# A change to a kernel

A Trainium2 kernel in raw Bass for eight cores. Each change is traced through the code before it is run; then its result is given, and at the end why.

## The inputs

From the reference program:

~~~python
kernel_name = 'mk_seq_preln_d1_jaxref_1024_3f63fe'
def setup_inputs(seed: int = 0):
    np.random.seed(seed)
    _w = jnp.asarray
    def _L0_attn_setup():
        import jax, jax.numpy as jnp
        import numpy as np
        N_HEAD = 16
        HEAD_DIM = 64
        N_LATENTS = N_HEAD // 2
        PAGE_SIZE = 16
        ROPE_THETA = 10000.0
        def _apply_rope(x, theta=ROPE_THETA):
            B, H, T, D = x.shape
            pos = jnp.arange(T, dtype=jnp.float32)
            freqs = 1.0 / theta ** (jnp.arange(0, D, 2, dtype=jnp.float32) / D)
            ang = pos[:, None] * freqs[None, :]
            cos, sin = (jnp.cos(ang), jnp.sin(ang))
            xr = x.reshape(B, H, T, D // 2, 2)
            x0, x1 = (xr[..., 0], xr[..., 1])
            out = jnp.stack([x0 * cos - x1 * sin, x0 * sin + x1 * cos], axis=-1)
            return out.reshape(B, H, T, D)
        key = jax.random.key(seed)
        ks = jax.random.split(key, 9)
        B, T, C, D = (1, 2048, 1024, HEAD_DIM)
        L = N_LATENTS
        x = jax.random.normal(ks[0], (B, T, C), dtype=jnp.float32)
        w = lambda k, shp: jax.random.normal(k, shp, dtype=jnp.float32) * 0.02
        return {'x': x, 'Wq': w(ks[1], (C, C)), 'Wk': w(ks[2], (C, C)), 'Wv': w(ks[3], (C, C)), 'lat_k': jax.random.normal(ks[4], (1, L, D), dtype=jnp.float32) / np.sqrt(D), 'lat_v': jax.random.normal(ks[5], (1, L, D), dtype=jnp.float32) / np.sqrt(D), 'W_lk': w(ks[6], (D, C)), 'W_lv': w(ks[7], (D, C)), 'W_out': w(ks[8], (C, C))}
    _L0_attn_in = _L0_attn_setup()
    def _L0_ffn_setup():
        import jax, jax.numpy as jnp
        import numpy as np
        E = 8
        TOP_K = 2
        D = 1024
        H = 2 * D
        key = jax.random.key(seed)
        k0, k1, k2, k3, k4 = jax.random.split(key, 5)
        scale = 0.02
        x = jax.random.normal(k0, (4, 2048, D), dtype=jnp.float32)
        Wg = jax.random.normal(k1, (D, E), dtype=jnp.float32) * scale
        W1 = jax.random.normal(k2, (E, D, H), dtype=jnp.float32) * scale
        W2 = jax.random.normal(k3, (E, D, H), dtype=jnp.float32) * scale
        W3 = jax.random.normal(k4, (E, H, D), dtype=jnp.float32) * scale
        return {'x': x, 'Wg': Wg, 'W1': W1, 'W2': W2, 'W3': W3}
    _L0_ffn_in = _L0_ffn_setup()
    _d = {
        "L0_attn_x": _L0_attn_in["x"],
        "L0_attn_Wq": _L0_attn_in["Wq"],
        "L0_attn_Wk": _L0_attn_in["Wk"],
        "L0_attn_Wv": _L0_attn_in["Wv"],
        "L0_attn_lat_k": _L0_attn_in["lat_k"],
        "L0_attn_lat_v": _L0_attn_in["lat_v"],
        "L0_attn_W_lk": _L0_attn_in["W_lk"],
        "L0_attn_W_lv": _L0_attn_in["W_lv"],
        "L0_attn_W_out": _L0_attn_in["W_out"],
        "L0_ffn_Wg": _L0_ffn_in["Wg"],
        "L0_ffn_W1": _L0_ffn_in["W1"],
        "L0_ffn_W2": _L0_ffn_in["W2"],
        "L0_ffn_W3": _L0_ffn_in["W3"],
    }
    _x0 = _d["L0_attn_x"]
    _d["L0_attn_x"] = jax.random.normal(jax.random.fold_in(jax.random.key(seed), 1), (2, 8192, 1024), dtype=_x0.dtype)
    del _x0
    return _d
~~~

## The kernel

This version passes the check below. Parts that the changes do not touch are left out, as marked.

~~~python
import numpy as np
import ml_dtypes
import concourse.bass as bass
import concourse.mybir as mybir
from concourse import bacc
from concourse.bass_utils import run_bass_kernel_spmd
F32 = mybir.dt.float32
BF16 = mybir.dt.bfloat16
I32 = mybir.dt.int32
U32 = mybir.dt.uint32
AF = mybir.ActivationFunctionType
ALU = mybir.AluOpType
AX = mybir.AxisListType
B = 2
DM = 1024
NCH = 8
NPAIR = 8
# ... lines 18 to 20 left out
NEXP = 8
NFC = 16
# ... lines 23 to 26 left out
OWN = 2048
NBLK = 16
NTILE = 4
# ... lines 30 to 35 left out
NWR = 14
NPIECE = 24 * NEXP
# ... lines 38 to 51 left out
    kind, i, p, kb = UNITS[u]
    return 0 if kind == "lat" or kb < 16 * i else 128 * ((kb - 16 * i) // 4)
def seg_of(u):
    kind, i, p, kb = UNITS[u]
    return SEGN[i, p, kb // 8]
def reckon():
    job = {}
    def put(item, engine, ns, *after):
        job[item] = (engine, ns, after)
# ... lines 61 to 107 left out
    for i in range(4):
# ... lines 109 to 120 left out
        for a in ts:
            vv(a, 1)
# ... lines 123 to 129 stand in the diff
            io, po, jo = SEGS[s - NKV]
            old = [(("A", NUMBER["key", io, po, 8 * jo + 6]), 0)]
        need = [(("KS", 2 * j + n, p // 2), 3000) for n in range(2)]
        need += [(("VS", 2 * j + n, p // 4), 3000) for n in range(2)]
        put(("SL", s), "SP", 120, *old, *need)
# ... lines 135 to 141 left out
    before = [None, None]
    for u, (kind, i, p, kb) in enumerate(UNITS):
# ... lines 144 to 179 left out
    for b in range(NBLK):
        i, tb = divmod(b, 4)
        put(("XR", b), "SP", 60, *([(("XM", b - 2), 0), (("X2S", b - 2), 4000)] if b >= 2 else [(("NM", 4), 0)]))
        for hf in range(2):
            fill("OP", (b, hf), 1740, ("OE", b, hf), "DVE", 700, (("WO",), 14000),
                 *[((("NM", 8 * i + p)), 120) for p in range(NPAIR)], more=[(("XR", b), land)])
# ... lines 186 to 192 stand in the diff
        fill("RK", (b,), 150, ("PO", b), "DVE", 4500, (("TP", b), 120), more=[(("GE", b), 150)])
        put(("SC", b), "POOL", 2500, (("PO", b), 150))
    last = [((k, a, 3, 1), 0) for a in range(12, 16) for k in ("KP+", "VP+")] + [(("QP+", 3, 3, 1), 0)]
    for n in range(NWR):
        put(("PL", n), "POOL", 1100, *last)
# ... lines 198 to 208 left out
    at = {x: 0.0 for x in job}
# ... lines 210 to 291 left out
def heapq_pop(heap):
    top = heap[0]
    x = heap.pop()
    if heap:
        heap[0] = x
        n = 0
        while True:
# ... lines 299 to 303 left out
            if heap[n][:2] <= heap[m][:2]:
                break
# ... lines 306 to 324 stand in the diff
    order, _, _ = reckon()
    nth = {}
# ... lines 327 to 351 left out
    def inp(name, shape, dt=F32):
        return nc.dram_tensor(name, shape, dt, kind="ExternalInput").ap()
# ... lines 354 to 361 left out
    latk = inp("latk", [64, NLAT])
    latv = inp("latv", [64, 32])
    wg = inp("wg", [128, NCH * NEXP])
    wuvy = inp("wuvy", [NPIECE, 128, 2048])
    ctab = inp("ctab", [128, T], BF16)
# ... lines 367 to 380 stand in the diff
    def sb(name, shape, dt, at=None):
        size = int(np.prod(shape[1:])) * (2 if dt == BF16 else 4)
        size = -(-size // 32) * 32
        off = place[0] if at is None else at
        if at is None:
            place[0] += size
# ... lines 387 to 409 stand in the diff
    st6 = sb("st6", [128, 2, 6], F32)
    st62 = sb("st62", [128, 2, 6], F32)
# ... lines 412 to 421 left out
    eq = sb("eq", [128, 2, 2, NEXP], F32)
    selb = sb("selb", [128, 2, NEXP], BF16)
    dif = sb("dif", [128, 2, 2], F32)
    exg = sb("exg", [128, 2, 1], F32)
# ... lines 426 to 432 stand in the diff
    wx_sb = sb("wx_sb", [128, NCH, DM], BF16)
    wv_sb = sb("wv_sb", [128, NCH, DM], BF16)
    wq_sb = wx_sb
    wo_sb = sb("wo_sb", [128, NCH, DM], BF16)
# ... lines 437 to 444 left out
    xs = sb("xs", [128, 2, DM], F32)
    qsl = sb("qsl", [128, NQS, TT], BF16)
    attnb = sb("attnb", [128, NAT, TT], BF16)
# ... lines 448 to 458 stand in the diff
    latv_sb = sb("latv_sb", [64, 32], BF16, at=x2at + 4160)
    ring = sb("ring", [128, NWR, 16, 128], BF16, at=base)
    at = base + NWR * 4096
    xtm = sb("xtm", [128, NCH, 4, TT], BF16, at=at)
    hat = at + 32768
    hid = sb("hid", [128, NFC, 2, 2, TT], BF16, at=hat)
# ... lines 465 to 472 stand in the diff
        return pF[:, bank_of[x], :]
    def second(x):
# ... lines 475 to 477 left out
    with nc.Block() as blk:
        @blk.sync
        def _(sp):
# ... lines 481 to 486 stand in the diff
                    m = x[1]
                    if m >= 2:
                        sp.wait_ge(S["d_stat"], nth["ST", m - 2])
                    sp.dma_start(out=xs[:, m % 2, :], in_=xr[128 * m:128 * (m + 1), :]).then_inc(S[f"ld_s{m % 2}"], 16)
                elif kind == "CL":
                    a = x[1]
                    if a >= NXB:
                        sp.wait_ge(S["d_k"], nth["KE", a - NXB, 3, 1])
# ... lines 495 to 505 stand in the diff
                    if s >= NKV:
                        io, po, jo = SEGS[s - NKV]
# ... lines 508 to 523 left out
                elif kind == "XR":
                    b = x[1]
                    if b >= 2:
                        sp.wait_ge(S["d_xn"], nth["XM", b - 2])
                        sp.wait_ge(S[f"st_x{b % 2}"], 16 * (b // 2))
                    else:
                        sp.wait_ge(S["d_lv"], 2)
                    sp.dma_start(out=x2[:, b % 2, :], in_=xr[TT * b:TT * b + 128, :]).then_inc(S[f"ld_r{b % 2}"], 16)
# ... lines 532 to 579 stand in the diff
                        a = x[1]
                        if a >= NXB:
# ... lines 582 to 613 left out
                                    in_=vsb[:, n % 2, :, :, :].rearrange("p r k c -> p r (k c)")).then_inc(S[f"st_v{n % 2}"], 16)
                    elif kind == "SC":
# ... lines 616 to 625 stand in the diff
                            g.wait_ge(S["p_q"], 4 * 2 * NTILE)
# ... lines 627 to 648 stand in the diff
                old = bank_before[x]
                if old is None:
# ... lines 651 to 672 left out
                elif kind == "LG":
                    pe.wait_ge(S["d_top"], nth["TP", *key])
# ... lines 675 to 681 stand in the diff
                if begins:
                    bank_free(x)
# ... lines 684 to 812 left out
                elif kind in ("OP", "OP+"):
# ... lines 814 to 816 left out
                    if kind == "OP":
                        pe.wait_ge(S["ld_wo"], 16)
                        pe.wait_ge(S["d_nrm"], nth["NM", 8 * i + 7])
# ... lines 820 to 822 left out
                    if kind == "OP+":
                        m.then_inc(S["p_o"], 1)
                elif kind == "TR":
                    b = x[1]
                    pe.wait_ge(S["d_xn"], nth["XM", b])
# ... lines 828 to 835 left out
                elif kind == "RK":
                    b = x[1]
                    pe.wait_ge(S["d_top"], nth["TP", b])
                    if b:
                        pe.wait_ge(S["d_pos"], nth["PO", b - 1])
                    pe.matmul(fbank(x)[:, 0:NEXP], tri_b, selb[:, b % 2, :], start=True, stop=False)
# ... lines 842 to 847 stand in the diff
                    pe.wait_ge(S["d_xe"], n - 1)
                for kc in range(NCH):
                    m = pe.transpose(ps[2][:, n % 2, :].bitcast(BF16)[:, 128 * kc:128 * (kc + 1)], xrow[:, n % 3, 128 * kc:128 * (kc + 1)], ident_b)
                m.then_inc(S["p_xt"], 1)
            def rows_out(y):
                pe.wait_ge(S["a_ye"], y + 1)
                if y >= 2:
                    pe.wait_ge(S["d_yt"], y - 1)
# ... lines 856 to 858 left out
                m.then_inc(S["p_yt"], 1)
# ... lines 860 to 864 left out
            pe.wait_ge(S["d_m"], 1)
            for e in range(NEXP):
                pe.reg_load(many, mreg[0:1, e:e + 1])
                pe.move_shape([extent], [((one, many), (one, one), (one, one), (one, one))])
                pe.wait_ge(S["d_xe"], 16 * (e + 1))
                for c in range(NFC):
                    piece = 24 * e + c
                    for h in range(2):
                        v = 32 * e + 2 * c + h
                        if h == 0:
                            pe.wait_ge(W[piece % NWR], 16 * (piece // NWR + 1))
                        if e and v == 32 * e:
                            pe.wait_ge(S["a_ye"], 16 * e - 1)
                        elif e and v == 32 * e + 1:
                            rows_out(16 * e - 1)
                            pe.wait_ge(S["d_yt"], 16 * e)
                        if v >= 2:
                            pe.wait_ge(S["a_si"], v - 1)
# ... lines 883 to 887 left out
                        if e and v == 32 * e:
                            pe.wait_ge(S["a_ye"], 16 * e)
                        if v >= 2:
                            pe.wait_ge(S["d_h"], v - 1)
# ... lines 892 to 895 left out
                        m.then_inc(S["p_uv"], 1)
                pe.wait_ge(S["d_h"], 32 * (e + 1))
                for c in range(NCH):
                    piece = 24 * e + 16 + c
                    pe.wait_ge(W[piece % NWR], 16 * (piece // NWR + 1))
                    for h in range(2):
                        y = 16 * e + 2 * c + h
                        if y >= 2:
                            pe.wait_ge(S["a_ye"], y - 1)
# ... lines 905 to 909 left out
                        m.then_inc(S["p_y"], 1)
# ... lines 911 to 916 left out
        def _(a):
# ... lines 918 to 920 left out
            for x in order["ACT"]:
# ... lines 922 to 958 left out
                elif kind == "NR":
                    P = x[1]
                    a.wait_ge(S["p_n"], nth["N", P])
                    if P >= 2:
                        a.wait_ge(S["d_nrm"], nth["NM", P - 2])
# ... lines 964 to 967 left out
                elif kind == "R2":
                    b = x[1]
                    a.wait_ge(S["d_st2"], nth["XN", b])
                    if b >= 2:
                        a.wait_ge(S["d_xn"], nth["XM", b - 2])
# ... lines 973 to 977 left out
                elif kind == "GE":
                    b = x[1]
                    a.wait_ge(S["d_top"], nth["TP", b])
                    a.activation(exg[:, b % 2, :], dif[:, b % 2, 0:1], AF.Exp).then_inc(S["a_gate"], 1)
            a.preload_act_table_set("silu_and_others")
            for e in range(NEXP):
                for v in range(32 * e, 32 * (e + 1)):
                    c, h = divmod(v - 32 * e, 2)
                    a.wait_ge(S["p_uv"], v + 1)
                    a.activation(hid[:, c, h, :, :], ps[2 * (v % 2)][:, :, :], AF.Silu).then_inc(S["a_si"], 1)
                for y in range(16 * e, 16 * (e + 1)):
                    a.wait_ge(S["p_y"], y + 1)
                    if y >= 3:
                        a.wait_ge(S["p_yt"], y - 2)
                    a.copy(ytm[:, y % 3, :, :], ps[y % 2][:, :, :]).then_inc(S["a_ye"], 1)
        @blk.vector
# ... lines 994 to 1000 stand in the diff
                    v.wait_ge(S["p_lk"], 1)
                    v.tensor_copy(lk_sb[:, :, 0:8], fbank(("LK",))[:, 0:64].rearrange("p (r c) -> p r c", c=8)).then_inc(S["d_lk"], 1)
# ... lines 1003 to 1008 left out
                elif kind == "CE":
# ... lines 1010 to 1012 left out
                    v.tensor_tensor(part, part, fbank(("CM", w, hf)).unsqueeze(1).broadcast_to([128, NCH, 512]), ALU.subtract).then_inc(S["d_cm"], 1)
                elif kind == "ST":
# ... lines 1015 to 1021 left out
                    v.bn_stats(st6[:, 1, :], xs[:, m % 2, 512:1024]).then_inc(S["d_x"], 1)
                    done += 1
                    v.wait_ge(S["d_x"], done)
                    v.bn_aggr(mv[:, t % NXB, b, :], st6[:, :, :]).then_inc(S["d_stat"], 1)
                elif kind == "RBE":
# ... lines 1027 to 1030 left out
                    v.tensor_tensor(part, part, fbank(("RB", t)).unsqueeze(1).broadcast_to([128, 2, TT]), ALU.mult).then_inc(S["d_tab"], 1)
                elif kind in ("KE", "QE"):
# ... lines 1033 to 1047 left out
                    if s == 0:
# ... lines 1049 to 1052 left out
                        v.tensor_tensor(d3, got, si, ALU.mult).then_inc(sem, 1)
                    else:
                        v.tensor_tensor(d2, got, si, ALU.mult)
                        v.tensor_tensor(d4, got, co, ALU.mult).then_inc(S["d_x"], 1)
                        done += 1
                        v.wait_ge(S["d_x"], done)
# ... lines 1059 to 1061 left out
                        v.tensor_tensor(rot_sb[:, n % 2, 1, :], tmp[:, 2, :], tmp[:, 3, :], ALU.add).then_inc(sem, 1)
                elif kind == "VE":
# ... lines 1064 to 1069 left out
                    v.tensor_single_scalar(vsb[:, n % 2, :, tb, :], fbank(("VP", t, tb, hf)).rearrange("p (r c) -> p r c", c=128),
                                           rate[:, t % NXB, tb:tb + 1], ALU.mult).then_inc(S["d_v"], 1)
                elif kind == "M":
# ... lines 1073 to 1077 left out
                    v.tensor_tensor(part, part, mask_sb[:, (kb + h) % 4, :].unsqueeze(1).broadcast_to([128, 2, 128]), ALU.mult).then_inc(S["d_mask"], 1)
                elif kind == "AC":
# ... lines 1080 to 1082 left out
                    if P >= 2:
                        v.wait_ge(S["p_n"], nth["N", P - 2])
                        v.wait_ge(S["d_nrm"], nth["NM", P - 2])
                    v.tensor_copy(denb[:, P % 2, :], pA[:, 1, :])
                    v.tensor_copy(avf[:, P % 2, :], pA[:, 0, :]).then_inc(S["d_acc"], 1)
                elif kind == "NM":
# ... lines 1089 to 1091 left out
                    if P >= NAT:
                        io, po = divmod(P - NAT, NPAIR)
                        v.wait_ge(S["p_o"], max(nth["OP+", 4 * io + n, hf] for n in range(4) for hf in range(2)))
                    v.tensor_tensor(attnb[:, P % NAT, :], avf[:, P % 2, :], inv[:, P % 2, :], ALU.mult).then_inc(S["d_nrm"], 1)
                elif kind == "OE":
                    b, hf = x[1:]
                    v.wait_ge(S["p_o"], nth["OP+", b, hf])
                    v.wait_ge(S[f"ld_r{b % 2}"], 16 * (b // 2 + 1))
                    part = x2[:, b % 2, 512 * hf:512 * (hf + 1)]
                    v.tensor_tensor(part, part, fbank(("OP", b, hf)), ALU.add).then_inc(S["d_o"], 1)
                elif kind == "XN":
                    b = x[1]
                    v.wait_ge(S["d_o"], nth["OE", b, 1])
                    if b >= 2:
                        v.wait_ge(S["d_xn"], nth["XM", b - 2])
                    ge(v, S["d_st2"], nth[x] - 1)
                    v.bn_stats(st62[:, 0, :], x2[:, b % 2, 0:512])
                    v.bn_stats(st62[:, 1, :], x2[:, b % 2, 512:1024]).then_inc(S["d_x"], 1)
                    done += 1
                    v.wait_ge(S["d_x"], done)
                    v.bn_aggr(mv2[:, b % 2, :], st62[:, :, :]).then_inc(S["d_st2"], 1)
                elif kind == "XM":
                    b = x[1]
# ... lines 1115 to 1130 stand in the diff
                    b = x[1]
                    w = b % 2
                    v.wait_ge(S["p_l"], nth["LG", b])
                    if b >= 2:
                        v.wait_ge(S["d_pos"], nth["PO", b - 2])
                    v.tensor_copy(lgt[:, w, :], fbank(("LG", b))[:, 0:NEXP]).then_inc(S["d_x"], 1)
                    v.wait_ge(S["d_x"], done + 1)
                    v.max(top8[:, w, :], lgt[:, w, :]).then_inc(S["d_x"], 1)
                    v.wait_ge(S["d_x"], done + 2)
                    v.max_index(idx8[:, w, :], top8[:, w, :], lgt[:, w, :])
                    v.tensor_tensor(dif[:, w, 0:1], top8[:, w, 1:2], top8[:, w, 0:1], ALU.subtract).then_inc(S["d_x"], 1)
                    v.wait_ge(S["d_x"], done + 3)
                    v.tensor_copy(idxf[:, w, :], idx8[:, w, 0:2]).then_inc(S["d_x"], 1)
                    v.wait_ge(S["d_x"], done + 4)
                    for r in range(2):
                        m = v.tensor_single_scalar(eq[:, w, r, :], iota8, idxf[:, w, r:r + 1], ALU.is_equal)
                    m.then_inc(S["d_x"], 1)
                    v.wait_ge(S["d_x"], done + 5)
                    done += 5
                    v.tensor_tensor(selb[:, w, :], eq[:, w, 0, :], eq[:, w, 1, :], ALU.add).then_inc(S["d_top"], 1)
                elif kind == "PO":
# ... lines 1152 to 1156 left out
                    ge(v, S["d_pos"], nth[x] - 1)
                    v.tensor_tensor(rk_sb[:, :], fbank(("RK", b))[:, 0:NEXP], e2048, ALU.add)
# ... lines 1159 to 1180 stand in the diff
            v.wait_ge(S["d_x"], done + 1)
            v.tensor_copy(mreg[:, :], cntf[:, :]).then_inc(S["d_x"], 1)
            v.wait_ge(S["d_x"], done + 2)
# ... lines 1184 to 1209 stand in the diff
                for u in range(32 * e, 32 * (e + 1)):
                    c, h = divmod(u - 32 * e, 2)
                    v.wait_ge(S["a_si"], u + 1)
                    part = hid[:, c, h, :, :]
# ... lines 1214 to 1233 stand in the diff
    om = 10000.0 ** (-half.astype(np.float64) / 32.0)
    blocks = []
    for n in range(16):
        own = [q] + [r for r in range(4) if r != q]
        blocks += [4 * n + r for r in own]
# ... lines 1239 to 1246 left out
    cst = np.zeros((128, 5, 128), np.float32)
    cst[:, 0, :] = np.eye(128)
    cst[:, 1, :] = 1.0
    cst[:, 2, :] = (s < t)
# ... lines 1251 to 1261 stand in the diff
    w = np.asarray(w, dtype=np.float32)
    return np.ascontiguousarray(w.reshape(-1, 128, w.shape[1]).transpose(1, 0, 2)).reshape(128, -1)
def make_in_maps(x, Wq, Wk, Wv, lat_k, lat_v, W_lk, W_lv, W_out, Wg, W1, W2, W3):
    col = np.array([(4 * g + j) * 64 + 2 * i + s for g in range(4) for s in range(2) for j in range(4) for i in range(32)])
    pair = np.array([h * 64 + 2 * i + s for h in range(16) for s in range(2) for i in range(32)])
# ... lines 1267 to 1282 left out
    for c in range(8):
        b, q = c // 4, c % 4
        tok, ctab, stab, masks, cst, csf = host_constants(q)
# ... lines 1286 to 1306 left out
~~~

## The check

Each version is built for the chip and then run in the instruction-level simulator with its race detector on. The run must end, and the outputs must be finite and agree with the reference within bounds. A version can fail by a data race, a semaphore race, a deadlock, NaN or inf, wrong values, a read of memory that it has not written, or a refusal by the build. The simulator fills memory that was never written with NaN and refuses most reads of bytes that still belong to an earlier tile.

## Change 1, to the kernel above

~~~diff
--- before.py
+++ after.py
@@ -123,7 +123,6 @@
         for a in ts:
             kq(a, 3)
         qq(i, 3)
-    put(("ZF",), "SP", 1000, (("SL", 1), 0))
     for s, (i, p, j) in enumerate(SEGS):
         old = []
         if s >= NKV:
@@ -186,7 +185,8 @@
         put(("XN", b), "DVE", 1700, (("OE", b, 1), 0))
         put(("X2S", b), "SP", 60, (("OE", b, 1), 150))
         put(("R2", b), "ACT", 600, (("XN", b), 150))
-        put(("XM", b), "DVE", 800, (("R2", b), 150), *([(("SC", b - 2), 5000)] if b >= 2 else []))
+        put(("XM", b), "DVE", 800, (("R2", b), 150), *([(("XB", b - 2), 4000)] if b >= 2 else []))
+        put(("XB", b), "SP", 60, (("XM", b), 150))
         fill("TR", (b,), 480, ("TE", b), "DVE", 800, (("XM", b), 120))
         fill("LG", (b,), 450, ("TP", b), "DVE", 2500, (("TE", b), 120))
         put(("GE", b), "ACT", 250, (("TP", b), 150))
@@ -306,19 +306,20 @@
             heap[n], heap[m] = heap[m], heap[n]
             n = m
     return top
+LAST = [0, 4, 8, 12] + [n for n in range(16) if n % 4]
 def ge(eng, sem, value):
     if value > 0:
         eng.wait_ge(sem, value)
 SEMS = (
     "ld_c ld_l ld_w0 ld_w1 ld_w2 ld_wo ld_q0 ld_q1 ld_q2 ld_q3 ld_q4 ld_q5 ld_s0 ld_s1 ld_r0 ld_r1 "
     "ld_x0 ld_x1 ld_x2 ld_x3 ld_t0 ld_t1 ld_t2 ld_t3 ld_kv0 ld_kv1 ld_kv2 ld_kv3 ld_kv4 "
-    "st_k0 st_k1 st_v0 st_v1 st_z st_x0 st_x1 st_g0 st_g1 "
+    "st_k0 st_k1 st_v0 st_v1 st_z st_x0 st_x1 st_g0 st_g1 st_l ld_li "
     "g_ms "
     "p_lk p_lv p_cm p_rb p_k p_q p_v p_s p_a p_n p_o p_t p_l p_r p_ct "
     "a_rate a_v a_exp a_inv a_rate2 a_gate a_x "
     "d_lk d_lv d_cm d_stat d_tab d_k d_q d_v d_mask d_acc d_nrm d_o d_st2 d_xn d_xt d_top d_pos d_m d_x "
-    "ld_g0 ld_g1 ld_g2 st_y p_xt p_uv p_y p_yt a_si a_ye d_xe d_h d_yt "
-    "ld_a0 ld_a1 g_y0 g_y1 d_sum st_o0 st_o1 "
+    "p_ix d_ix ld_g0 ld_g1 ld_g2 p_xt p_uv p_y p_yt a_si a_ye d_xe d_h d_yt "
+    "ld_a0 ld_a1 ld_a2 ld_f d_sum st_a0 st_a1 st_a2 st_f "
 )
 def build_nc():
     nc = bacc.Bacc("TRN2", target_bir_lowering=False, dynamic_dma_scratch_size=8192)
@@ -367,14 +368,13 @@
     stab = inp("stab", [128, T], BF16)
     masks = inp("masks", [128, 4, 128], BF16)
     cst = inp("cst", [128, 5, 128], BF16)
-    csf = inp("csf", [128, 160])
+    csf = inp("csf", [128, 176])
     y_out = nc.dram_tensor("y_out", [OWN, DM], F32, kind="ExternalOutput").ap()
     k_scr = nc.dram_tensor("k_scr", [DM, T], BF16).ap()
     q_scr = nc.dram_tensor("q_scr", [DM, OWN], BF16).ap()
     v_scr = nc.dram_tensor("v_scr", [NPAIR, 128, T], BF16).ap()
-    x2_scr = nc.dram_tensor("x2_scr", [OWN, DM], F32).ap()
-    g_scr = nc.dram_tensor("g_scr", [NEXP * OWN, DM], BF16).ap()
-    y_scr = nc.dram_tensor("y_scr", [NEXP * OWN, DM], BF16).ap()
+    xn_scr = nc.dram_tensor("xn_scr", [OWN, DM], BF16).ap()
+    lists = nc.dram_tensor("lists", [NEXP * OWN, 2], F32).ap()
     S = {name: nc.alloc_semaphore(name) for name in SEMS.split()}
     W = [nc.alloc_semaphore(f"ld_p{n}") for n in range(NWR)]
     place = [8320]
@@ -387,23 +387,20 @@
         assert off + size <= 229344, (name, off + size)
         return nc.alloc_sbuf_tensor_at(name, shape, dt, offset=off)
     cst_sb = sb("cst_sb", [128, 5, 128], BF16)
-    csf_sb = sb("csf_sb", [128, 160], F32)
-    mask_sb = sb("mask_sb", [128, 4, 128], BF16)
+    csf_sb = sb("csf_sb", [128, 176], F32)
     ident_b, ones_b, tri_b, sel_b = (cst_sb[:, n, :] for n in range(4))
     lat1 = cst_sb[:, 4, :]
     ident_f = csf_sb[:, 0:128]
     iota8 = csf_sb[:, 128:136]
     e2048 = csf_sb[:, 136:144]
     eps_t = csf_sb[:, 144:145]
-    mean_b = sb("mean_b", [128, 128], BF16)
+    own_tok = csf_sb[:, 145:161]
     wg_sb = sb("wg_sb", [128, NCH, NEXP], BF16)
-    lk_sb = sb("lk_sb", [128, NPAIR, 32], BF16)
-    lv_sb = sb("lv_sb", [128, NPAIR, 128], BF16)
     posl = sb("posl", [128, NBLK, 2], I32)
-    posg = sb("posg", [128, NBLK, 2], I32)
-    ypos = sb("ypos", [128, NBLK, 2], I32)
-    yt1 = sb("yt1", [128, NBLK, 2], I32)
-    gate = sb("gate", [128, NBLK, 2], F32)
+    lst = sb("lst", [128, NBLK, 2, 2], F32)
+    gone_at = place[0]
+    gone = sb("gone", [128, 128, 2], F32)
+    gout = sb("gout", [128, 4, NEXP, 4], F32)
     selsum = sb("selsum", [128, NEXP], BF16)
     cntf = sb("cntf", [128, NEXP], F32)
     mreg = sb("mreg", [128, NEXP], I32)
@@ -426,7 +423,8 @@
     rk_sb = sb("rk_sb", [128, NEXP], F32)
     rkm = sb("rkm", [128, 2, NEXP], F32)
     posf = sb("posf", [128, 2], F32)
-    ptmp = sb("ptmp", [128, 2, 2], I32)
+    tin = sb("tin", [128, NEXP, 16], I32, at=gone_at)
+    tout = sb("tout", [128, 4, NEXP, 4], I32, at=gone_at + 512)
     base = place[0]
     xb = sb("xb", [128, NXB, NCH, TT], BF16)
     wk_sb = sb("wk_sb", [128, NCH, DM], BF16)
@@ -448,11 +446,14 @@
     avf = sb("avf", [128, 2, TT], F32)
     denb = sb("denb", [128, 2, TT], BF16)
     inv = sb("inv", [128, 2, TT], F32)
+    mask_sb = sb("mask_sb", [128, 4, 128], BF16)
+    mean_b = sb("mean_b", [128, 128], BF16)
+    lk_sb = sb("lk_sb", [128, NPAIR, 32], BF16)
+    lv_sb = sb("lv_sb", [128, NPAIR, 128], BF16)
     x2at = place[0]
     x2 = sb("x2", [128, 2, DM], F32)
     xn2 = sb("xn2", [128, 2, DM], BF16)
     xn2t = sb("xn2t", [128, NCH, 128], BF16)
-    zero = xn2t
     wlk_sb = sb("wlk_sb", [64, DM], BF16, at=x2at)
     wlv_sb = sb("wlv_sb", [64, DM], BF16, at=x2at + 2048)
     latk_sb = sb("latk_sb", [64, NLAT], BF16, at=x2at + 4096)
@@ -465,8 +466,13 @@
     ytm = sb("ytm", [128, 3, 2, TT], BF16, at=hat + 65536)
     ytok = sb("ytok", [128, 16, DM], BF16, at=hat + 65536 + 6144)
     xrow = sb("xrow", [128, 3, DM], BF16, at=hat + 65536 + 6144 + 32768)
-    yg = sb("yg", [128, 2, 2, DM], BF16, at=hat)
-    acc = sb("acc", [128, 2, DM], F32, at=hat + 8192)
+    acc = sb("acc", [128, 3, DM], F32, at=hat + 65536 + 6144 + 32768 + 6144)
+    accx = sb("accx", [128, 8, DM], F32, at=at)
+    accr = sb("accr", [128, NWR, DM], F32, at=base)
+    last_acc = [accx[:, n, :] for n in range(8)]
+    last_acc += [accr[:, (NPIECE - 14 + n) % NWR, :] for n in range(6)] + [acc[:, 0, :], acc[:, 1, :]]
+    lin = sb("lin", [128, 128, 2], F32, at=hat + 65536)
+    lout = sb("lout", [32, 512, 2], F32, at=hat + 65536 + 1024)
     ps = [nc.alloc_psum_tensor(f"ps{n}", [128, 2, 512], F32) for n in range(4)]
     pS, pA, pF = ps[0:2], ps[2], ps[3]
     def fbank(x):
@@ -481,6 +487,8 @@
             sp.dma_start(out=cst_sb[:, :, :], in_=cst[:, :, :]).then_inc(S["ld_c"], 16)
             sp.dma_start(out=csf_sb[:, :], in_=csf[:, :]).then_inc(S["ld_c"], 16)
             sp.dma_start(out=mask_sb[:, :, :], in_=masks[:, :, :]).then_inc(S["ld_c"], 16)
+            sp.wait_ge(S["g_ms"], 6)
+            sp.dma_start(out=lists[:, :].rearrange("(p n) c -> p (n c)", p=128), in_=gone[:, :, :].rearrange("p n c -> p (n c)")).then_inc(S["st_z"], 16)
             for x in order["SP"]:
                 kind = x[0]
                 if kind == "XS":
@@ -495,11 +503,6 @@
                         sp.wait_ge(S["d_q"], nth["QE", (a - NXB) // 4, 3, 1])
                     for n, tab in enumerate((ctab, stab)):
                         sp.dma_start(out=ctb[:, a % NXB, n, :], in_=tab[:, TT * a:TT * (a + 1)]).then_inc(S[f"ld_t{a % NXB}"], 16)
-                elif kind == "ZF":
-                    sp.wait_ge(S["g_ms"], 5)
-                    for n in range(16):
-                        sp.dma_start(out=g_scr[1024 * n:1024 * (n + 1), :].rearrange("(p a) c -> p a c", p=128),
-                                     in_=zero[:, :, :].rearrange("p a b -> p (a b)").unsqueeze(1).broadcast_to([128, 8, DM])).then_inc(S["st_z"], 16)
                 elif kind == "SL":
                     s = x[1]
                     i, p, j = SEGS[s]
@@ -532,48 +535,30 @@
                 elif kind == "X2S":
                     b = x[1]
                     sp.wait_ge(S["d_o"], nth["OE", b, 1])
-                    sp.dma_start(out=x2_scr[128 * b:128 * (b + 1), :], in_=x2[:, b % 2, :]).then_inc(S[f"st_x{b % 2}"], 16)
+                    sp.dma_start(out=y_out[128 * b:128 * (b + 1), :], in_=x2[:, b % 2, :]).then_inc(S[f"st_x{b % 2}"], 16)
+                elif kind == "XB":
+                    b = x[1]
+                    sp.wait_ge(S["d_xn"], nth["XM", b])
+                    sp.dma_start(out=xn_scr[128 * b:128 * (b + 1), :], in_=xn2[:, b % 2, :]).then_inc(S[f"st_g{b % 2}"], 16)
+            sp.wait_ge(S["st_l"], 32 * NBLK)
+            sp.dma_start(out=lin[:, :, :], in_=lists[:, :].rearrange("(t r) c -> t r c", r=128)).then_inc(S["ld_li"], 16)
+            sp.dma_start(out=lout[:, :, :], in_=lists[:, :].rearrange("(t r) c -> t r c", r=512)).then_inc(S["ld_li"], 16)
             for n in range(2):
-                sp.wait_ge(S[f"st_g{n}"], 32 * 8)
                 sp.wait_ge(S[f"st_x{n}"], 16 * 8)
-            for e in range(NEXP + 1):
-                for t in range(16):
-                    n = 16 * e + t
-                    if e < NEXP and (t < 3 or e == 0):
-                        if n >= 3:
-                            sp.wait_ge(S["p_xt"], n - 2)
-                        sp.dma_start(out=xrow[:, n % 3, :], in_=g_scr[128 * n:128 * (n + 1), :]).then_inc(S[f"ld_g{n % 3}"], 16)
-                if e and e < NEXP:
-                    for t in range(3, 16):
-                        n = 16 * e + t
-                        sp.wait_ge(S["p_xt"], n - 2)
-                        sp.dma_start(out=xrow[:, n % 3, :], in_=g_scr[128 * n:128 * (n + 1), :]).then_inc(S[f"ld_g{n % 3}"], 16)
-                if e:
-                    sp.wait_ge(S["d_yt"], 16 * e)
-                    sp.dma_start(out=y_scr[OWN * (e - 1):OWN * e, :].rearrange("(a p) c -> p a c", p=128),
-                                 in_=ytok[:, :, :]).then_inc(S["st_y"], 16)
-            for n in range(NBLK):
-                if n >= 2:
-                    sp.wait_ge(S[f"st_o{n % 2}"], 16 * (n // 2))
-                else:
-                    sp.wait_ge(S["p_y"], 16 * NEXP)
-                sp.dma_start(out=acc[:, n % 2, :], in_=x2_scr[128 * n:128 * (n + 1), :]).then_inc(S[f"ld_a{n % 2}"], 16)
-                if n:
-                    sp.wait_ge(S["d_sum"], 2 * n)
-                    sp.dma_start(out=y_out[128 * (n - 1):128 * n, :], in_=acc[:, (n - 1) % 2, :]).then_inc(S[f"st_o{(n - 1) % 2}"], 16)
-            sp.wait_ge(S["d_sum"], 2 * NBLK)
-            sp.dma_start(out=y_out[128 * (NBLK - 1):, :], in_=acc[:, 1, :]).then_inc(S["st_o1"], 16)
-            for n in range(2):
-                sp.wait_ge(S[f"st_o{n}"], 16 * 8)
+            for n in range(3):
+                sp.wait_ge(S[f"st_a{n}"], 16 * len(range(n, 16 * (NEXP - 1), 3)))
+            sp.wait_ge(S["st_f"], 16 * 16)
         @blk.gpsimd
         def _(g):
             g.memset(mean_b[:, :], 1.0 / DM).then_inc(S["g_ms"], 1)
             g.memset(lk_sb[:, :, :], 0.0).then_inc(S["g_ms"], 1)
             g.memset(lv_sb[:, :, :], 0.0).then_inc(S["g_ms"], 1)
             g.memset(selsum[:, :], 0.0).then_inc(S["g_ms"], 1)
-            g.memset(zero[:, :, :], 0.0).then_inc(S["g_ms"], 1)
-            with g.register("top") as bound:
+            g.memset(gone[:, :, 0], 2.0 * OWN).then_inc(S["g_ms"], 1)
+            g.memset(gone[:, :, 1], 0.0).then_inc(S["g_ms"], 1)
+            with g.register("top") as bound, g.register("own") as own:
                 g.reg_mov(bound, NEXP * OWN - 1)
+                g.reg_mov(own, OWN - 1)
                 for x in order["POOL"]:
                     kind = x[0]
                     if kind == "XL":
@@ -616,10 +601,10 @@
                         b = x[1]
                         g.wait_ge(S["d_pos"], nth["PO", b])
                         if b == 0:
-                            g.wait_ge(S["st_z"], 16 * 16)
+                            g.wait_ge(S["st_z"], 16)
                         for r in range(2):
-                            g.indirect_dma_start(g_scr[:, :], bass.IndirectOffsetOnAxis(posg[:, b, r:r + 1], 0), xn2[:, b % 2, :], None,
-                                                 bounds_check=bound, oob_is_err=False).then_inc(S[f"st_g{b % 2}"], 16)
+                            g.indirect_dma_start(lists[:, :], bass.IndirectOffsetOnAxis(posl[:, b, r:r + 1], 0), lst[:, b, r, :], None,
+                                                 bounds_check=bound, oob_is_err=False).then_inc(S["st_l"], 16)
                     elif kind == "PL":
                         if x[1] == 0:
                             g.wait_ge(S["p_k"], 4 * 2 * NXT)
@@ -627,22 +612,80 @@
                             g.wait_ge(S["p_v"], 4 * 2 * NXT)
                         n = x[1]
                         g.dma_start(out=ring[:, n, :, :].rearrange("p c n -> p (c n)"), in_=wuvy[n, :, :]).then_inc(W[n], 16)
-                for n in range(NWR, NPIECE):
-                    m = n - NWR
-                    e, c = divmod(m, 24)
+                def piece(n):
+                    e, c = divmod(n - NWR, 24)
+                    if n >= NPIECE:
+                        return
                     if c < 16:
                         g.wait_ge(S["p_uv"], 32 * e + 2 * c + 2)
                     else:
                         g.wait_ge(S["p_y"], 16 * e + 2 * (c - 16) + 2)
                     g.dma_start(out=ring[:, n % NWR, :, :].rearrange("p c n -> p (c n)"), in_=wuvy[n, :, :]).then_inc(W[n % NWR], 16)
-                g.wait_ge(S["st_y"], 16 * NEXP)
-                g.wait_ge(S["d_m"], 3)
-                for n in range(NBLK):
-                    if n >= 2:
-                        g.wait_ge(S["d_sum"], 2 * (n - 1))
-                    for r in range(2):
-                        g.indirect_dma_start(yg[:, n % 2, r, :], None, y_scr[:, :], bass.IndirectOffsetOnAxis(ypos[:, n, r:r + 1], 0),
-                                             bounds_check=bound, oob_is_err=False).then_inc(S[f"g_y{n % 2}"], 16)
+                def rows_of(n):
+                    if n >= 3:
+                        g.wait_ge(S["p_xt"], n - 2)
+                    g.indirect_dma_start(xrow[:, n % 3, :], None, xn_scr[:, :], bass.IndirectOffsetOnAxis(tin[:, n // 16, n % 16:n % 16 + 1], 0),
+                                         bounds_check=own, oob_is_err=False).then_inc(S[f"ld_g{n % 3}"], 16)
+                def sums_done(e):
+                    for k in range(3):
+                        ge(g, S[f"st_a{k}"], 16 * len(range(k, 16 * e + 16, 3)))
+                def take(e, n):
+                    m = 16 * e + n
+                    if n == 0:
+                        sums_done(e - 1)
+                    elif e < NEXP - 1 and m >= 3:
+                        g.wait_ge(S[f"st_a{m % 3}"], 16 * (m // 3))
+                    if e == NEXP - 1:
+                        g.indirect_dma_start(last_acc[n], None, y_out[:, :], bass.IndirectOffsetOnAxis(tout[:, n // 4, e, n % 4:n % 4 + 1], 0),
+                                             bounds_check=own, oob_is_err=False).then_inc(S["ld_f"], 16)
+                    else:
+                        g.indirect_dma_start(acc[:, m % 3, :], None, y_out[:, :], bass.IndirectOffsetOnAxis(tout[:, n // 4, e, n % 4:n % 4 + 1], 0),
+                                             bounds_check=own, oob_is_err=False).then_inc(S[f"ld_a{m % 3}"], 16)
+                def give(e, n):
+                    m = 16 * e + n
+                    if e == NEXP - 1:
+                        g.wait_ge(S["d_sum"], 16 * e + LAST.index(n) + 1)
+                        g.indirect_dma_start(y_out[:, :], bass.IndirectOffsetOnAxis(tout[:, n // 4, e, n % 4:n % 4 + 1], 0), last_acc[n], None,
+                                             bounds_check=own, oob_is_err=False).then_inc(S["st_f"], 16)
+                    else:
+                        g.wait_ge(S["d_sum"], m + 1)
+                        g.indirect_dma_start(y_out[:, :], bass.IndirectOffsetOnAxis(tout[:, n // 4, e, n % 4:n % 4 + 1], 0), acc[:, m % 3, :], None,
+                                             bounds_check=own, oob_is_err=False).then_inc(S[f"st_a{m % 3}"], 16)
+                for n in range(2):
+                    g.wait_ge(S[f"st_g{n}"], 16 * 8)
+                    g.wait_ge(S[f"st_x{n}"], 16 * 8)
+                g.wait_ge(S["d_nrm"], NTILE * NPAIR)
+                g.wait_ge(S["p_o"], 2 * NBLK)
+                g.memset(xrow[:, :, :], 0.0).then_inc(S["g_ms"], 1)
+                g.wait_ge(S["g_ms"], 7)
+                g.wait_ge(S["d_ix"], 3)
+                for n in range(16):
+                    rows_of(n)
+                for e in range(NEXP):
+                    for c in range(NFC):
+                        piece(24 * e + c + NWR)
+                        if e:
+                            if c == 0:
+                                g.wait_ge(S["d_yt"], 16 * e)
+                            take(e - 1, c)
+                            if c >= 2:
+                                give(e - 1, c - 2)
+                    if e:
+                        give(e - 1, 14)
+                        give(e - 1, 15)
+                    if e + 1 < NEXP:
+                        for t in range(3):
+                            rows_of(16 * (e + 1) + t)
+                        for c in range(NCH):
+                            piece(24 * e + 16 + c + NWR)
+                            for t in (2 * c + 3, 2 * c + 4):
+                                if t < 16:
+                                    rows_of(16 * (e + 1) + t)
+                g.wait_ge(S["p_uv"], 32 * NEXP)
+                for n in range(16):
+                    take(NEXP - 1, n)
+                for n in LAST:
+                    give(NEXP - 1, n)
         @blk.tensor
         def _(pe):
             def bank_free(x):
@@ -675,7 +718,7 @@
                 elif kind == "RK":
                     pe.wait_ge(S["d_pos"], nth["PO", *key])
             pe.wait_ge(S["ld_c"], 48)
-            pe.wait_ge(S["g_ms"], 5)
+            pe.wait_ge(S["g_ms"], 6)
             for x in order["PE"]:
                 kind = x[0]
                 begins = x in bank_of
@@ -842,6 +885,13 @@
                     pe.matmul(fbank(x)[:, 0:NEXP], ones_b, selsum[:, :], start=False, stop=True).then_inc(S["p_r"], 1)
             pe.wait_ge(S["d_pos"], NBLK)
             pe.matmul(pF[:, 0, 0:NEXP], ones_b, selsum[:, :]).then_inc(S["p_ct"], 1)
+            pe.wait_ge(S["ld_li"], 32)
+            pe.matmul(pF[:, 1, 0:128], lin[:, :, 0], ident_f)
+            for c in range(2):
+                for n in range(4):
+                    m = pe.matmul(pF[:, 1, 128 + 128 * c + 32 * n:160 + 128 * c + 32 * n],
+                                  lout[:, :, :].rearrange("t (i j) c -> t c j i", j=4)[:, c, n, :], ident_f[0:32, 0:32])
+            m.then_inc(S["p_ix"], 1)
             def rows_in(n):
                 pe.wait_ge(S[f"ld_g{n % 3}"], 16 * (n // 3 + 1))
                 if n >= 2:
@@ -994,7 +1044,9 @@
         def _(v):
             done = 0
             v.wait_ge(S["ld_c"], 48)
-            v.wait_ge(S["g_ms"], 5)
+            v.wait_ge(S["g_ms"], 6)
+            for r in range(2):
+                v.tensor_copy(lst[:, :, r, 0], own_tok)
             for x in order["DVE"]:
                 kind = x[0]
                 if kind == "LKE":
@@ -1115,16 +1167,14 @@
                     v.wait_ge(S["a_rate2"], nth["R2", b])
                     v.wait_ge(S["d_st2"], nth["XN", b])
                     if b >= 2:
-                        v.wait_ge(S[f"st_g{b % 2}"], 32 * (b // 2))
+                        v.wait_ge(S[f"st_g{b % 2}"], 16 * (b // 2))
                         v.wait_ge(S["p_t"], nth["TR", b - 2])
                     v.tensor_scalar(xn2[:, b % 2, :], x2[:, b % 2, :], mv2[:, b % 2, 0:1], rate2[:, b % 2, 0:1],
                                     ALU.subtract, ALU.mult).then_inc(S["d_xn"], 1)
                 elif kind == "TE":
                     b = x[1]
                     v.wait_ge(S["p_t"], nth["TR", b])
-                    if b == 0:
-                        v.wait_ge(S["st_z"], 16 * 16)
-                    else:
+                    if b:
                         v.wait_ge(S["p_l"], nth["LG", b - 1])
                     v.tensor_copy(xn2t[:, :, :].rearrange("p c n -> p (c n)"), fbank(("TR", b)).bitcast(BF16)).then_inc(S["d_xt"], 1)
                 elif kind == "TP":
@@ -1159,22 +1209,14 @@
                     v.tensor_tensor(selsum[:, :], selsum[:, :], selb[:, w, :], ALU.add)
                     v.tensor_single_scalar(dif[:, w, 1:2], exg[:, w, :], 1.0, ALU.add).then_inc(S["d_x"], 1)
                     v.wait_ge(S["d_x"], done + 1)
-                    v.reciprocal(gate[:, b, 0:1], dif[:, w, 1:2])
+                    v.reciprocal(lst[:, b, 0, 1:2], dif[:, w, 1:2])
                     v.tensor_tensor(rkm[:, :, :], eq[:, w, :, :], rk_sb[:, :].unsqueeze(1).broadcast_to([128, 2, NEXP]), ALU.mult).then_inc(S["d_x"], 1)
                     v.wait_ge(S["d_x"], done + 2)
-                    v.tensor_tensor(gate[:, b, 1:2], gate[:, b, 0:1], exg[:, w, :], ALU.mult)
+                    v.tensor_tensor(lst[:, b, 1, 1:2], lst[:, b, 0, 1:2], exg[:, w, :], ALU.mult)
                     v.reduce_sum(posf[:, :], rkm[:, :, :], AX.X).then_inc(S["d_x"], 1)
                     v.wait_ge(S["d_x"], done + 3)
-                    v.tensor_copy(posl[:, b, :], posf[:, :]).then_inc(S["d_x"], 1)
-                    v.wait_ge(S["d_x"], done + 4)
-                    v.tensor_scalar(ptmp[:, 0, :], posl[:, b, :], 3, 5, ALU.bitwise_and, ALU.logical_shift_left)
-                    v.tensor_scalar(ptmp[:, 1, :], posl[:, b, :], 2, 31, ALU.logical_shift_right, ALU.bitwise_and)
-                    v.tensor_scalar(posg[:, b, :], posl[:, b, :], 7, 7, ALU.logical_shift_right, ALU.logical_shift_left).then_inc(S["d_x"], 1)
-                    v.wait_ge(S["d_x"], done + 5)
-                    v.tensor_tensor(posg[:, b, :], posg[:, b, :], ptmp[:, 0, :], ALU.bitwise_or).then_inc(S["d_x"], 1)
-                    v.wait_ge(S["d_x"], done + 6)
-                    done += 6
-                    v.tensor_tensor(posg[:, b, :], posg[:, b, :], ptmp[:, 1, :], ALU.bitwise_or).then_inc(S["d_pos"], 1)
+                    done += 3
+                    v.tensor_copy(posl[:, b, :], posf[:, :]).then_inc(S["d_pos"], 1)
             v.wait_ge(S["p_ct"], 1)
             v.wait_ge(S["d_pos"], NBLK)
             v.tensor_single_scalar(cntf[:, :], pF[:, 0, 0:NEXP], 3.0, ALU.add).then_inc(S["d_x"], 1)
@@ -1184,26 +1226,33 @@
             v.tensor_single_scalar(mreg[:, :], mreg[:, :], 2, ALU.logical_shift_right).then_inc(S["d_x"], 1)
             v.wait_ge(S["d_x"], done + 3)
             v.tensor_single_scalar(mreg[:, :], mreg[:, :], 1, ALU.max).then_inc(S["d_m"], 1)
-            v.tensor_scalar(ypos[:, :, :], posl[:, :, :], 11, 11, ALU.logical_shift_right, ALU.logical_shift_left)
-            v.tensor_scalar(yt1[:, :, :], posl[:, :, :], 3, 9, ALU.bitwise_and, ALU.logical_shift_left).then_inc(S["d_x"], 1)
-            v.wait_ge(S["d_x"], done + 4)
-            v.tensor_tensor(ypos[:, :, :], ypos[:, :, :], yt1[:, :, :], ALU.bitwise_or).then_inc(S["d_m"], 1)
-            v.wait_ge(S["d_m"], 2)
-            v.tensor_scalar(yt1[:, :, :], posl[:, :, :], 2, 511, ALU.logical_shift_right, ALU.bitwise_and).then_inc(S["d_x"], 1)
-            v.wait_ge(S["d_x"], done + 5)
-            v.tensor_tensor(ypos[:, :, :], ypos[:, :, :], yt1[:, :, :], ALU.bitwise_or).then_inc(S["d_m"], 1)
+            v.wait_ge(S["p_ix"], 1)
+            v.wait_ge(S["st_z"], 16)
+            v.tensor_copy(tin[:, :, :].rearrange("p e t -> p (e t)"), pF[:, 1, 0:128]).then_inc(S["d_ix"], 1)
+            v.tensor_copy(tout[:, :, :, :].rearrange("p q e j -> p (q e j)"), pF[:, 1, 128:256]).then_inc(S["d_ix"], 1)
+            v.tensor_copy(gout[:, :, :, :].rearrange("p q e j -> p (q e j)"), pF[:, 1, 256:384]).then_inc(S["d_ix"], 1)
             def rows_in(n):
                 t = n % 16
                 v.wait_ge(S["p_xt"], n + 1)
                 v.tensor_copy(xtm[:, :, :, 32 * t:32 * (t + 1)],
-                              ps[2][:, n % 2, :].bitcast(BF16).rearrange("p (c j i) -> p c j i", c=NCH, j=4)).then_inc(S["d_xe"], 1)
+                              ps[2][:, n % 2, :].bitcast(BF16).rearrange("p (c i j) -> p c j i", c=NCH, j=4)).then_inc(S["d_xe"], 1)
             def rows_out(y):
                 c, h = divmod(y % 16, 2)
                 v.wait_ge(S["p_yt"], y + 1)
                 if y % 16 == 0 and y:
-                    v.wait_ge(S["st_y"], y)
+                    v.wait_ge(S["d_sum"], y)
                 v.tensor_copy(ytok[:, 8 * h:8 * (h + 1), 128 * c:128 * (c + 1)],
                               ps[3][:, y % 2, :].bitcast(BF16).rearrange("p (n c) -> p n c", c=128)).then_inc(S["d_yt"], 1)
+            def add(e, n):
+                m = 16 * e + n
+                if e == NEXP - 1:
+                    v.wait_ge(S["ld_f"], 16 * 16)
+                    to = last_acc[n]
+                else:
+                    v.wait_ge(S[f"ld_a{m % 3}"], 16 * (m // 3 + 1))
+                    to = acc[:, m % 3, :]
+                v.wait_ge(S["d_yt"], 16 * e + (15 if n < 8 else 16))
+                v.scalar_tensor_tensor(to, ytok[:, n, :], gout[:, n // 4, e, n % 4:n % 4 + 1], to, ALU.mult, ALU.add).then_inc(S["d_sum"], 1)
             for n in range(16):
                 rows_in(n)
             for e in range(NEXP):
@@ -1214,20 +1263,19 @@
                     v.tensor_tensor(part, part, ps[2 * (u % 2) + 1][:, :, :], ALU.mult).then_inc(S["d_h"], 1)
                     if e and u == 32 * e:
                         rows_out(16 * e - 1)
+                    if e and h and c:
+                        add(e - 1, c - 1)
+                if e:
+                    add(e - 1, 15)
                 for y in range(16 * e, 16 * (e + 1)):
                     if e + 1 < NEXP:
                         rows_in(y + 16)
                     if y % 16:
                         rows_out(y - 1)
+            add(NEXP - 1, LAST[0])
             rows_out(16 * NEXP - 1)
-            for n in range(NBLK):
-                v.wait_ge(S[f"g_y{n % 2}"], 32 * (n // 2 + 1))
-                v.wait_ge(S[f"ld_a{n % 2}"], 16 * (n // 2 + 1))
-                for r in range(2):
-                    v.scalar_tensor_tensor(acc[:, n % 2, :], yg[:, n % 2, r, :], gate[:, n, r:r + 1], acc[:, n % 2, :],
-                                           ALU.mult, ALU.add).then_inc(S["d_sum"], 1)
-                    if r == 0:
-                        v.wait_ge(S["d_sum"], 2 * n + 1)
+            for n in LAST[1:]:
+                add(NEXP - 1, n)
     return nc
 def host_constants(q):
     half = np.arange(32)
@@ -1251,11 +1299,12 @@
     for r in range(4):
         cst[32 * r, 3, 64 * (r // 2):64 * (r // 2) + 64] = 1.0
         cst[32 * r:32 * r + NLAT, 4, 32 * r:32 * r + 32] = 1.0
-    csf = np.zeros((128, 160), np.float32)
+    csf = np.zeros((128, 176), np.float32)
     csf[:, 0:128] = np.eye(128)
     csf[:, 128:136] = np.arange(8)[None, :]
     csf[:, 136:144] = OWN * np.arange(8)[None, :]
     csf[:, 144] = EPS
+    csf[:, 145:161] = 128 * np.arange(16)[None, :] + np.arange(128)[:, None]
     bf = ml_dtypes.bfloat16
     return tok, ctab, stab, masks.astype(bf), cst.astype(bf), csf
 def by_partition(w):
~~~

### Trace

1. Hunks in order.
 - `reckon`: ZF goes; XM now depends on `XB(b-2)`; XB is a new SP item.
 - `SEMS`: `st_l ld_li p_ix d_ix ld_a2 ld_f st_a0..2 st_f` arrive; `st_y g_y* st_o*` go.
 - DRAM: `xn_scr` and `lists` replace `x2_scr`, `g_scr` and `y_scr`; `csf` has 176 columns.
 - SBUF: `lst`, `gone`, `gout`, and `tin`/`tout` over `gone`; mask, mean, lk and lv move behind `inv`; `acc`, `accx`, `accr`, `lin` and `lout` are new overlays.
 - SP: initial list fill, X2S into `y_out`, XB stores, list reloads, final waits.
 - POOL: memsets, 8-byte scatters, row gathers, `take`/`give` on `y_out`.
 - PE: list transposes into `pF` bank 1.
 - DVE: `lst`, PO, index copies, the `(c i j)` order, `add`.
 - Host: token table.

2. XB and XM. XM(b) writes `xn2[:, b%2]` after `st_g{b%2} >= 16*(b//2)`: b=2 waits 16, b=15 waits 112, one store per block of that parity. TR is still waited through `p_t`. The new store waits `d_xn`. The removed TE wait guarded the zero source, and nothing reads that source now. This closes.

3. Scatter. `gone` receives 4096.0 and 0.0; SP waits `g_ms` 6 and fills `lists`. SC waits `st_z` 16 at b=0, so scatters follow the fill. The scatter reads `lst[:, b, r, :]`. Column 0 comes from the two DVE copies at the start, column 1 from PO. The second gate write carries no increment, but the reduce behind it does, and `posl` waits `done+3` before it raises `d_pos`. PO makes three `d_x` increments and has `done += 3`. Is `st_l` enough? Two DMAs times 16 blocks times 16 is 512, which SP waits as `32 * NBLK`.

4. Index layouts. `lin[t, r]` holds list row 128t+r, so the first transpose gives `tin[r, e, t]`. `xrow` partition r is position 128t+r. With r=4i+j, the copy `(c i j)` puts it at part j, column 32t+i, so position 4k+j is column k. On output `ytok` n is 4j+q and partition p is column 128q+p, hence position 512q+4p+j. `lout` partition t is 4e+q, and slice j selects i=p, so `pF[p, 128+32j+4e+q]` is that list entry. It is read as `tout[:, n//4, e, n%4]`, which is j, e, q. Gates use the same order. These agree.

5. PE instructions. Shapes are [128,128] by [128,128] and [32,128] by [32,32], all fp32, output at most 128 columns, last column 383 of bank 1. Could a default start clear a neighbour's bits? The Trainium skill's PSUM page says a start clears bits, not data, and these groups use disjoint columns and never accumulate. Bank 1's earlier users are evacuated by `d_pos` 16. Later matmuls into ps[3] wait `d_xe` 16, which DVE raises after the three index copies. `tin`/`tout` fill exactly 1024 bytes of `gone`, and DVE waits `st_z` first. Closed.

6. Space. Base: 8320 + 1280+704+128+128+256+1024+512+96, then 128 for st6/st62, 224 for eq..exg, and 128 for rk_sb/rkm/posf, gives 12928 plus ten lines left out. The late end is base + 57344+32768+65536+6144+32768+6144+12288 = base+212992. The limit 229344 leaves 3424 bytes for the unseen buffers, which are of the visible kind, at most 128 bytes each. The early-phase total cannot be formed.

7. Overlays. `lin` and `lout` take 5120 of the 6144 bytes of `ytm`, written after `st_l`, hence after the last PO. ACT writes `ytm` only after `p_y`, which follows the PE reads. Before the `xrow` memset POOL waits `st_g`, `st_x`, `d_nrm` and `p_o`. `accx` is 32768 bytes, exactly `xtm`, and is filled after `p_uv` 256. `accr` n=0..5 uses slots of pieces 178..183, expert 7's c=10..15, whose readers are counted by `p_uv`; no later piece enters them. `acc[0]` and `acc[1]` are free after `sums_done(6)`.

8. Rows not gathered. Index 4096 exceeds 2047, so the DMA skips them. `xrow` was zeroed. Does `add` read `acc` rows that were never written, for example m=1, positions 512 and up? `acc` is at base+200704..212992. No memset covers it. It should lie over early buffers: the `xrow` guards name `d_nrm` and `p_o`, and behind `inv` come 3840 bytes of moved tables and 14336 of x2/xn2/xn2t. If `inv` reaches base+194560, the early phase reaches about base+212736 or further. Lines that fix the exact offset are left out, so this stays a small open risk. Old bytes there are finite fp32 or bf16 pairs; the result rows are skipped on `give` as well. `accx` and `accr` lie over bf16 data, also finite.

9. Junk `ytok` rows times gate 0: these come from old PSUM columns, scores or earlier products, finite. The fp32 indices in `pF` are at most 4096. No infinity is found.

10. `take`/`give` counts. m=3: `st_a0 >= 16`, and give(0,0) was issued at c=2. m=16: `sums_done(0)` waits 6, 5, 5 stores. Last: SP waits len(range(n,112,3)). For each k, one load and one store are in flight at most, since take(m+3) waits the store of m. `ld_a` waits 16*(m//3+1). Expert 7 waits all 256 of `ld_f`. Each expert lists a token once, so loads and stores within one expert touch disjoint rows; `sums_done` separates experts. The first takes wait `st_x` 128 each, so X2S has landed.

11. Cycle hunt. Expert e, iteration c: `piece` waits `p_uv` 32e+2c+2; give(e-1,c-2) waits the add that DVE does at c-1, whose load POOL issued at c-2. DVE at c needs take(c-1), issued in POOL's iteration c-1. PE needs only pieces up to 24e+13 at the expert's start, loaded as 24(e-1)+16+7+14. At c=0, `d_yt` 16e needs PE's rows_out at v=32e+1, which needs no later piece. `ytok` rewrite waits `d_sum` y, and y=16 has 16 adds ahead on DVE.

12. Gathers in the y phase. Rows t=0..2 come ahead; after `p_y` 16e+2c+2 POOL issues t=2c+3 and 2c+4. PE at y=16e+2c+1 needs t=2c+1 at most, present. Row t=4 waits `p_xt` for t=1. At the end `piece(n >= 192)` returns, the last piece 191 is at e=7, c=9. DVE's add(7,0) waits `d_yt` 127, already reached before rows_out(127), and the takes do not depend on it. give order is `LAST`, matching DVE's. No cycle.

13. Operands. The add has both SBUF tensors starting in partition 0 and a fp32 pointer scalar, so the quadrant rule holds. POOL touches no PSUM. XM through XB use SP plain bf16 copies, no cast.

14. Weighing. No certain fault was found. The riskiest access is the in-place gather and scatter on `y_out` across experts, closed by `sums_done` with exact counts and by `st_x` before the first take. Remaining doubt: unseen offsets under `acc`, unseen early space, and how overlapping indirect DMAs are judged; the earlier scatters into `g_scr` also ran unordered with each other on distinct rows. The forecast is a pass.

Verdict before the run: it passes the check (chance of passing: 77 in 100).

### Result

The version passed the check. It also gave the right result on a Trainium2 chip.

## Why change 1 passed

A near version deadlocked:

~~~text
DeadlockException: Deadlock detected!
simulate(): machine quiescent with 6 timeline(s) still parked — deadlock:
  Core 0: DVE is stuck at I-42275 (TensorCopy, kernel.py:1181): st_z (Sem133) is 16 and must be >= 256. Everything found on this core that adds to it has run; SP I-128 (DMACopy, kernel.py:491) is the last in program order.
  Core 0: PE is stuck at I-6067 (EventSemaphore, just before kernel.py:877): d_xt (Sem177) is 0 and must be >= 1. DVE I-42275 (TensorCopy, kernel.py:1181) would add 1, but DVE is stuck at it; 15 more instructions would add to it.
[cut]
~~~

From that version to this one:

~~~diff
--- before.py
+++ after.py
@@ -634,5 +634,5 @@
                     if n == 0:
                         sums_done(e - 1)
-                    elif m >= 3:
+                    elif e < NEXP - 1 and m >= 3:
                         g.wait_ge(S[f"st_a{m % 3}"], 16 * (m // 3))
                     if e == NEXP - 1:
@@ -1168,5 +1168,5 @@
                     v.wait_ge(S["d_st2"], nth["XN", b])
                     if b >= 2:
-                        v.wait_ge(S[f"st_g{b % 2}"], 32 * (b // 2))
+                        v.wait_ge(S[f"st_g{b % 2}"], 16 * (b // 2))
                         v.wait_ge(S["p_t"], nth["TR", b - 2])
                     v.tensor_scalar(xn2[:, b % 2, :], x2[:, b % 2, :], mv2[:, b % 2, 0:1], rate2[:, b % 2, 0:1],
@@ -1175,7 +1175,5 @@
                     b = x[1]
                     v.wait_ge(S["p_t"], nth["TR", b])
-                    if b == 0:
-                        v.wait_ge(S["st_z"], 16 * 16)
-                    else:
+                    if b:
                         v.wait_ge(S["p_l"], nth["LG", b - 1])
                     v.tensor_copy(xn2t[:, :, :].rearrange("p c n -> p (c n)"), fbank(("TR", b)).bitcast(BF16)).then_inc(S["d_xt"], 1)
~~~

The easiest place to break is a wait whose increments the change reduces. `st_z` now gets one 16, from the fill of `lists`; the old fill gave 16 × 16 = 256. The near version kept `v.wait_ge(S["st_z"], 16 * 16)` in TE for b = 0. Its message shows this: `st_z` is 16, must be at least 256, SP I-128 is the last that adds, and PE then lacks `d_xt`. Here TE still waits `p_t`, and `if b:` also `p_l`, but no longer `st_z`. No DMA reads `xn2t` as a zero source now, so nothing is lost.

The other two hunks lower or skip similar waits, hidden behind that stop and not run alone. XB adds 16 per block where two scatters added 32, so `32 * (b // 2)` at b = 2 would ask 32 of a count of 16; `16 * (b // 2)` matches. For expert 7, `elif m >= 3` would ask `st_a1` for 608 at m = 115, while `give` adds 16 × 37 = 592 to it; `e < NEXP - 1` skips that. The skipped waits are not needed: `sums_done(6)` has waited for all earlier stores, and `last_acc` gives each tile its own buffer.

The rule comes from the code and the message: a wait may not exceed what its producers add.

The trace in hindsight. The forecast was right. Steps 2 and 10 decided it: step 2 matched `st_g` at 16 per block and saw that the TE wait guarded a zero source that nothing reads now, though it never set 256 against 16.

Step 10, "take(m+3) waits the store of m", is false for expert 7: `e < NEXP - 1` skips the wait for m = 113 to 127, and its 16 loads share `ld_f`.
Step 13, "XM through XB use SP", is false: XM is `v.tensor_scalar`; XB alone is on SP.

Step 8 guessed at `inv`. Its "base+212736" is 256 bytes short of the end of `acc`, base+212992, so that bound alone would not cover it. Steps 6 and 12 rest on left-out sizes and on PE's row calls. The pass settles space and unwritten reads in the simulator; the chip gave the right result.

To carry over. When a change replaces several DMAs by fewer, or gives the last round its own semaphore, total the increments each old semaphore still receives and compare every remaining wait with that total, the last trip included.
